# A change to a kernel

A Trainium2 kernel in raw Bass. Each change is traced through the code before it is run; then its result is given, and at the end why.

## The inputs

From the reference program:

~~~python
kernel_name = 'mk_decoder_preln_d1_seqx_r8_6a9439'
~~~

The reference program's inputs, by name, type and shape:

~~~text
x: float32 [4, 256, 128]
ctx_1024: float32 [4, 64, 128]
L0_attn_w_qkv: float32 [128, 384]
L0_attn_ln_w: float32 [128]
L0_attn_w_proj: float32 [128, 128]
L0_xattn_ln_gamma: float32 [128]
L0_xattn_ln_beta: float32 [128]
L0_xattn_w_q: float32 [128, 1024]
L0_xattn_w_kv: float32 [128, 2048]
L0_xattn_w_out: float32 [1024, 128]
L0_xattn_b_out: float32 [128]
L0_xattn_gate: float32 [1]
L0_ffn_router_w: float32 [16, 128]
L0_ffn_bias: float32 [16]
L0_ffn_gate_w: float32 [16, 128, 128]
L0_ffn_up_w: float32 [16, 128, 128]
L0_ffn_down_w: float32 [16, 128, 128]
L0_ffn_sh_gate_w: float32 [128, 256]
L0_ffn_sh_up_w: float32 [128, 256]
L0_ffn_sh_down_w: float32 [256, 128]
~~~

## The kernel

This version passes the check below. Parts that the changes do not touch are left out, as marked.

~~~python
from contextlib import ExitStack
import concourse.bass as bass
from concourse import mybir
F32 = mybir.dt.float32
F32R = mybir.dt.float32r
ALU = mybir.AluOpType
ACT = mybir.ActivationFunctionType
AX = mybir.AxisListType
P = 128
QUAD = 32
def decoder_layer(
    nc: bass.Bass,
# ... lines 13 to 33 left out
):
    B, T, D = x_in.shape
    NT = B * T // P
    TPB = T // P
    LS = 32
    HD = 8
    H1 = D // HD
    NR = 4
    NG = P // LS
    HR = H1 // NR
    VA = HR * (HD + 1)
    CTX = ctx_in.shape[1]
# ... lines 46 to 48 left out
    NPAIR = H2 // 2
    E, _, F = gate_w.shape
    NSH = sh_gate_w.shape[1] // F
    NE = E + NSH
    NGRP = 4
    EPG = E // NGRP
    TOPK = 4
# ... lines 56 to 61 stand in the diff
    assert D == P and F == P and CTX == 64 and HR == 4 and NR * QUAD == P and LS == QUAD
    with ExitStack() as ctx:
        def sb(name, shape, dt=F32):
            return ctx.enter_context(nc.sbuf_tensor(name, shape, dt))
        def sem(name):
            return ctx.enter_context(nc.semaphore(name))
        bank = [ctx.enter_context(nc.psum_tensor(f"bank{i}", [P, 512], F32)) for i in range(4, 8)]
        wide = ctx.enter_context(nc.psum_tensor("wide", [P, 4, 512], F32))
        bank = [wide[:, i, :] for i in range(4)] + [b[:, :] for b in bank]
        wqkv_sb = sb("wqkv_sb", [P, 3 * D])
        wproj_sb = sb("wproj_sb", [P, D])
        wq_sb = sb("wq_sb", [P, INNER])
        wkv_sb = sb("wkv_sb", [P, 2 * INNER])
        wout_sb = sb("wout_sb", [P, NPAIR, D])
        lnw_col = sb("lnw_col", [P, 1])
        gamma_col = sb("gamma_col", [P, 1])
        beta_col = sb("beta_col", [P, 1])
        row = sb("row", [1, D + E + 1])
        rowb = sb("rowb", [P, D + E + 1])
# ... lines 81 to 89 stand in the diff
        headsel = sb("headsel", [P, H1])
        hmask = sb("hmask", [P, HR])
        wq_col = sb("wq_col", [P, 1])
        half = sb("half", [P, 2])
        tgate = sb("tgate", [P, 1])
        bias_out = sb("bias_out", [P, D])
        x = sb("x", [P, NT, D])
        stats = sb("stats", [P, 3, 2, 6])
        mv = sb("mv", [P, 3, NT, 2])
        ve = sb("ve", [P, 3, NT, 1])
        rstd = sb("rstd", [P, 3, NT, 1])
        xn = sb("xn", [P, 3, 2, D])
        xnT = sb("xnT", [P, 2, P])
        sq = sb("sq", [P, 2, D])
# ... lines 104 to 106 left out
        qkn = sb("qkn", [P, 2, 2, D])
        qT = sb("qT", [P, 2, P])
        kbd = sb("kbd", [P, 2, NG, HR, LS])
        vbd = sb("vbd", [P, 3, NG, NR, HR, HD + 1])
        s1 = sb("s1", [P, 2, H1, LS])
        mx1 = sb("mx1", [P, 2, H1])
        p1 = sb("p1", [P, 2, H1 * LS])
        p1T = sb("p1T", [P, NR, P])
        rs1 = sb("rs1", [P, H1])
        yn = sb("yn", [P, H1, HD])
        yT = sb("yT", [P, P])
# ... lines 118 to 124 stand in the diff
        s2 = sb("s2", [P, H2, CTX])
        mx2 = sb("mx2", [P, 2, H2])
        p2 = sb("p2", [P, 3, H2, CTX])
        sum2 = sb("sum2", [P, 2, H2])
        rs2 = sb("rs2", [P, 2, H2])
        p2T = sb("p2T", [P, NPAIR, P])
        xb = sb("xb", [P, 2, D])
        x3T = sb("x3T", [P, 2, P])
        x3hi = sb("x3hi", [P, NT * P], F32R)
        x3lo = sb("x3lo", [P, NT * P], F32R)
        eneg = sb("eneg", [P, NT, E])
        score = sb("score", [P, NT, E])
        biased = sb("biased", [P, NT, E])
        r_a = sb("r_a", [P, NT, E])
        r_b = sb("r_b", [P, NT, E])
        r_c = sb("r_c", [P, NT, E])
        r_p = sb("r_p", [P, NT, NGRP, 2])
        r_q = sb("r_q", [P, NT, NGRP, 2])
        r_g = sb("r_g", [P, 6, NT, NGRP])
        cmp_a = sb("cmp_a", [P, NT, NGRP, NGRP])
        cmp_b = sb("cmp_b", [P, NT, NGRP, NGRP])
        lower = sb("lower", [P, NGRP, NGRP])
# ... lines 147 to 157 stand in the diff
        row_l = sem("row_loaded")
        rw_l = sem("router_loaded")
        ctx_l = sem("ctx_loaded")
        wq_l = sem("wq_loaded")
# ... lines 162 to 171 stand in the diff
        hm_r = sem("hmask_ready")
        rowb_r = sem("rowb_ready")
        tg_r = sem("tgate_ready")
        bo_r = sem("bias_out_ready")
        bn_s = [sem(f"bn{i}") for i in range(3)]
        mv_s = [sem(f"mv{i}") for i in range(3)]
        ve_s = [sem(f"ve{i}") for i in range(3)]
        rstd_s = [sem(f"rstd{i}") for i in range(3)]
        xn_s = [sem(f"xn{i}") for i in range(3)]
        xT_s = [sem(f"xT{i}") for i in range(3)]
# ... lines 182 to 208 left out
        f_copied = sem("fold_copied")
# ... lines 210 to 222 left out
        wsplit_hi = sem("w_hi")
        wsplit_lo = sem("w_lo")
        x3T_s = sem("x3T_copied")
        x3hi_s = sem("x3hi")
        x3lo_s = sem("x3lo")
# ... lines 228 to 231 left out
        route = sem("route_step")
        comb_s = sem("combine_ready")
        h_s = sem("h_done")
        u_s = sem("u_done")
        sil_s = sem("silu_done")
        g_s = sem("act_done")
        y_s = sem("down_done")
        acc_s = sem("accumulated")
        T1, QK, FOLD, PV = bank[4], bank[5], bank[6], bank[7]
# ... lines 241 to 262 stand in the diff
            sp.dma_start(ctx_sb[:, :, :], ctx_in.rearrange("(n c) s d -> (c s) n d", c=2)).then_inc(ctx_l, 16)
            sp.dma_start(lnw_col[:, :], ln_w.rearrange("(p o) -> p o", o=1)).then_inc(small_l, 16)
            sp.dma_start(gamma_col[:, :], gamma.rearrange("(p o) -> p o", o=1)).then_inc(small_l, 16)
            sp.dma_start(beta_col[:, :], beta.rearrange("(p o) -> p o", o=1)).then_inc(small_l, 16)
            sp.dma_start(row[:, 0:D], b_out.rearrange("(o d) -> o d", o=1)).then_inc(row_l, 16)
            sp.dma_start(row[:, D:D + E], router_bias.rearrange("(o d) -> o d", o=1)).then_inc(row_l, 16)
            sp.dma_start(row[:, D + E:D + E + 1], gate.rearrange("(o d) -> o d", o=1)).then_inc(row_l, 16)
            sp.dma_start(wq_sb[:, :], w_q).then_inc(wq_l, 16)
            sp.dma_start(wkv_sb[:, :], w_kv).then_inc(wkv_l, 16)
            sp.dma_start(wproj_sb[:, :], w_proj).then_inc(wproj_l, 16)
            sp.dma_start(wout_sb[:, :, :], w_out.rearrange("(j p) d -> p j d", p=P)).then_inc(wout_l, 16)
# ... lines 274 to 287 stand in the diff
                sp.dma_start(ot[t], x[:, t, :]).then_inc(stored, 16)
# ... lines 289 to 344 stand in the diff
                                   rs2[:, t % 2, :].unsqueeze(2).to_broadcast([P, H2, CTX]),
                                   ALU.mult).then_inc(pn2_s, 1)
            def add_bias(t):
                pool.wait_ge(res1_s, t + 1)
# ... lines 349 to 379 stand in the diff
                    sc.wait_ge(v_s, t - 1)
                sc.copy(xnT[:, t % 2, :], T1[:, 0:P]).then_inc(xnT_s, 1)
            def squares(t):
                sc.wait_ge(qk_s, t + 1)
                for n in range(2):
                    if t >= 1:
                        sc.wait_ge(ss_s, 2 * t)
                    sc.activation(sq[:, n, :], QK[:, n * D:(n + 1) * D], ACT.Square,
                                  accum_out=ss[:, t, n:n + 1]).then_inc(ss_s, 1)
            def scale_qk(t):
# ... lines 390 to 392 left out
                for n in range(2):
                    sc.activation(qkn[:, t % 2, n, :], QK[:, n * D:(n + 1) * D], ACT.Copy,
                                  scale=rqk[:, t, n:n + 1]).then_inc(qkn_s, 1)
# ... lines 396 to 402 stand in the diff
                    qs = slice(QUAD * h, QUAD * (h + 1))
                    sc.copy(vbd[qs, t % 3, :, :, h, 0:HD],
                            T1[qs, VCOL:VCOL + P].rearrange("p (g r d) -> p g r d", g=NG, r=NR)).then_inc(vbd_s, 1)
            def copy_qT(t):
# ... lines 407 to 411 left out
                sc.activation(qT[:, t % 2, :], T1[:, P:2 * P], ACT.Copy, scale=wq_col[:, :]).then_inc(qT_s, 1)
# ... lines 413 to 417 left out
            def copy_p1T(t):
# ... lines 419 to 421 left out
                sc.copy(p1T[:, :, :].rearrange("p r q -> p (r q)"), PV[:, :]).then_inc(p1Tc_s, 1)
            def copy_yT(t):
# ... lines 424 to 426 left out
                sc.copy(yT[:, :], PV[:, 2 * P:3 * P]).then_inc(yT_s, 1)
            def copy_fold(u):
                kind, j = u
                n = unit_no[u]
                sc.wait_ge(f_ready, n + 1)
                if kind == "ctx":
                    sc.copy(ctxT[:, :, :].rearrange("p b s -> p (b s)"), FOLD[:, 0:B * CTX]).then_inc(f_copied, 1)
                elif kind == "wq":
                    sc.activation(wqT[:, 4 * j:4 * j + 4, :].rearrange("p j d -> p (j d)"), FOLD[:, :], ACT.Copy,
# ... lines 436 to 446 stand in the diff
                    sc.copy(qk_fold[:, :, j, :], FOLD[:, :].rearrange("p (b s) -> p b s", b=B)).then_inc(f_copied, 1)
                else:
                    sc.activation(vo_fold[:, j, :, :].rearrange("p b d -> p (b d)"), FOLD[:, :], ACT.Copy,
                                  scale=tgate[:, :]).then_inc(f_copied, 1)
            def copy_xn2T(t):
                sc.wait_ge(xT_s[1], t + 1)
# ... lines 453 to 456 left out
                sc.activation(xn2T[:, t % 2, :], T1[:, 0:P], ACT.Identity, scale=gamma_col[:, :],
# ... lines 458 to 464 left out
            def copy_p2T(t):
                for n in range(2):
# ... lines 467 to 469 left out
                    sc.copy(p2T[:, 4 * n:4 * n + 4, :].rearrange("p j q -> p (j q)"), PT2[n]).then_inc(p2Tc_s, 1)
            def copy_x3T(t):
                sc.wait_ge(xT_s[2], t + 1)
                if t >= 2:
                    sc.wait_ge(x3lo_s, t - 1)
                    sc.wait_ge(lg_s, t - 1)
                sc.copy(x3T[:, t % 2, :], T1[:, P:2 * P]).then_inc(x3T_s, 1)
                sc.wait_ge(x3T_s, t + 1)
                sc.copy(x3hi[:, t * P:(t + 1) * P], x3T[:, t % 2, :]).then_inc(x3hi_s, 1)
# ... lines 479 to 485 stand in the diff
                if 2 <= i < NT + 2:
                    copy_p1T(i - 2)
                if i < NT:
# ... lines 489 to 494 stand in the diff
                for u in us[1:2]:
                    copy_fold(u)
                if i < NT:
# ... lines 498 to 506 left out
                if i == NT:
                    sc.wait_ge(rwT_p, 1)
                    sc.copy(rwT[:, :], T1[:, 3 * P:3 * P + E]).then_inc(rwT_s, 1)
# ... lines 510 to 514 left out
                    copy_x3T(i - NT - 4)
                if NT + 1 <= i < 2 * NT + 1:
# ... lines 517 to 527 stand in the diff
                dve.bn_stats(stats[:, n, t % 2, :], x[:, t, :]).then_inc(bn_s[n], 1)
                dve.wait_ge(bn_s[n], t + 1)
                dve.bn_aggr(mv[:, n, t, :], stats[:, n, t % 2, :]).then_inc(mv_s[n], 1)
            def norm_apply(n, t):
                dve.wait_ge(rstd_s[n], t + 1)
                if t >= 2:
                    dve.wait_ge(xT_s[n], t - 1)
                dve.tensor_scalar(xn[:, n, t % 2, :], x[:, t, :], mv[:, n, t, 0:1], rstd[:, n, t, :],
                                  ALU.subtract, ALU.mult).then_inc(xn_s[n], 1)
# ... lines 537 to 586 left out
            def softmax2_sum(t):
                dve.wait_ge(p2_s, t + 1)
                dve.tensor_reduce(sum2[:, t % 2, :], p2[:, t % 3, :, :], AX.X, ALU.add).then_inc(sum2_s, 1)
# ... lines 590 to 593 left out
            def residual2(t):
                dve.wait_ge(o2_s, t + 1)
                dve.wait_ge(xb_s, t + 1)
                dve.wait_ge(xn_s[1], t + 1)
                dve.tensor_tensor(x[:, t, :], OUT2[:, 0:D], xb[:, t % 2, :], ALU.add).then_inc(res2_s, 1)
            def split_x3(t):
                dve.wait_ge(x3hi_s, t + 1)
                dve.tensor_tensor(x3lo[:, t * P:(t + 1) * P], x3T[:, t % 2, :],
# ... lines 602 to 608 stand in the diff
                    dve.wait_ge(headsel_r, 2)
                    dve.tensor_reduce(hmask[:, :], headsel[:, :].rearrange("p (r h) -> p h r", r=NR), AX.X,
                                      ALU.add).then_inc(hm_r, 1)
                    dve.wait_ge(hm_r, 1)
                    dve.wait_ge(small_l, 48)
                    dve.tensor_scalar(hmask[:, :], hmask[:, :], lnw_col[:, :], None, ALU.mult).then_inc(hm_r, 1)
                    dve.tensor_scalar(wq_col[:, :], lnw_col[:, :], float(HD) ** -0.5, None, ALU.mult).then_inc(hm_r, 1)
# ... lines 616 to 622 left out
                if i + 1 < NT:
                    dve.wait_ge(x_in_s[i + 1], 16)
# ... lines 625 to 637 stand in the diff
                    softmax2_sum(i - NT - 2)
                if NT + 4 <= i < 2 * NT + 4:
# ... lines 640 to 644 left out
            step = [0]
            def then(ins):
# ... lines 647 to 740 stand in the diff
                pe.wait_ge(xn_s[n], t + 1)
                pe.transpose(dst, xn[:, n, t % 2, :], ident[:, :]).then_inc(xT_s[n], 1)
            def project_qkv(t):
# ... lines 744 to 748 left out
                pe.matmul(QK[:, 0:2 * D], xnT[:, t % 2, :], wqkv_sb[:, 0:2 * D], start=True, stop=True).then_inc(qk_s, 1)
            def project_v(t):
                for h in range(HR):
                    wv = wqkv_sb[:, 2 * D:3 * D].rearrange("p (r h d) -> p r h d", r=NR, h=HR)[:, :, h, :]
                    for g in range(NG):
# ... lines 754 to 796 left out
            def fold(u):
# ... lines 798 to 805 left out
                elif kind == "wq":
                    pe.wait_ge(wq_l, 16)
                    for m in range(4):
                        last = pe.transpose(FOLD[:, m * P:(m + 1) * P], wq_sb[:, (4 * j + m) * P:(4 * j + m + 1) * P],
                                            ident[:, :])
                elif kind == "kv":
                    pe.wait_ge(wkv_l, 16)
                    for m in range(2):
                        last = pe.matmul(FOLD[:, m * B * CTX:(m + 1) * B * CTX],
                                         wkv_sb[:, m * INNER + j * P:m * INNER + (j + 1) * P],
                                         ctxT[:, :, :].rearrange("p b s -> p (b s)"), start=True, stop=True)
                elif kind == "A":
                    last = pe.matmul(FOLD[:, :], wqT[:, j, :], k2[:, j % 2, :, :, :].rearrange("p b h s -> p (b h s)"),
                                     start=True, stop=True)
# ... lines 820 to 826 stand in the diff
                b = t // TPB
# ... lines 828 to 834 stand in the diff
                for n in range(2):
                    last = pe.matmul(wide[:, 2 * (t % 2) + n, :], xn2T[:, t % 2, :], fold_b[:, n * 512:(n + 1) * 512],
                                     start=True, stop=True)
                last.then_inc(S2_s, 1)
            def transpose_p2(t):
# ... lines 840 to 845 stand in the diff
                    last = pe.transpose(PT2[j // 4][:, (j % 4) * P:(j % 4 + 1) * P], p2[:, t % 3, 2 * j:2 * j + 2, :].rearrange("p h k -> p (h k)"),
                                        ident[:, :])
                last.then_inc(p2T_s, 1)
            def output2(t):
# ... lines 850 to 853 left out
                for j in range(NPAIR):
                    last = pe.matmul(OUT2[:, 0:D], p2T[:, j, :], vo_fold[:, j, b, :], start=(j == 0), stop=(j == NPAIR - 1))
                last.then_inc(o2_s, 1)
            def logits(t):
# ... lines 858 to 864 stand in the diff
                        pe.wait_ge(qT_s, i)
                    transpose_xn(0, i, T1[:, 0:P])
# ... lines 867 to 909 left out
                    transpose_xn(2, t, T1[:, P:2 * P])
                if NT + 3 <= i < 2 * NT + 3:
# ... lines 912 to 949 stand in the diff
        "L0_ffn_sh_down_w"]
def kernel(**inputs):
# ... lines 952 to 965 left out
~~~

## The check

Each version is built for the chip and then run in the instruction-level simulator with its race detector on. The run must end, and the outputs must be finite and agree with the reference within bounds. A version can fail by a data race, a semaphore race, a deadlock, NaN or inf, wrong values, a read of memory that it has not written, or a refusal by the build. The simulator fills memory that was never written with NaN and refuses most reads of bytes that still belong to an earlier tile. The race detector takes semaphore waits and drains, with what follows from them, as order. Queue order serves between TensorE's matmuls and transposes, except in the row-tile case below; on another engine it does not order a compute instruction's write after an earlier compute instruction's read, whatever the distance. It also counts as data races, when nothing orders them, two engines on one PSUM bank and 32-partition quadrant, reads included; two matmuls from different row tiles of one tiling mode into one bank and quadrant; and two Pool instructions in which different Q7 cores both read or both write the same 16 partitions, the cores being counted from each operand's start partition. A wait on an engine's compute instruction covers its earlier compute instructions. Most reads of SBUF or PSUM bytes last written under another tensor's name are refused, padding included.

## Change 1, to the kernel above

~~~diff
--- before.py
+++ after.py
@@ -56,6 +56,7 @@
     CHUNK = 512
     NCH = B * T // CHUNK
     TPC = CHUNK // P
+    RING = 4
     LN_EPS = 1e-5
     RMS_EPS = 1e-6
     NEG = -3.0e38
@@ -81,9 +82,9 @@
         rw_sb = sb("rw_sb", [E, D])
         rwT = sb("rwT", [P, E])
         ctx_sb = sb("ctx_sb", [P, 2, D])
-        gu_w = sb("gu_w", [P, 2, NE, F])
-        gu_hi = sb("gu_hi", [P, 2, NE, F], F32R)
-        gu_lo = sb("gu_lo", [P, 2, NE, F], F32R)
+        gu_w = sb("gu_w", [P, RING, 2, F])
+        gu_hi = sb("gu_hi", [P, RING, 2, F], F32R)
+        gu_lo = sb("gu_lo", [P, RING, 2, F], F32R)
         dn_w = sb("dn_w", [P, NE, D])
         ident = sb("ident", [P, P])
         causal = sb("causal", [P, LS])
@@ -118,7 +119,7 @@
         ctxT = sb("ctxT", [P, B, CTX])
         wqT = sb("wqT", [P, NPAIR, D])
         k2 = sb("k2", [P, 2, B, 2, CTX])
-        v2 = sb("v2", [P, 2, B, 2, CTX])
+        v2 = sb("v2", [P, NPAIR, B, 2, CTX])
         qk_fold = sb("qk_fold", [P, B, NPAIR, 2 * CTX])
         vo_fold = sb("vo_fold", [P, NPAIR, B, D])
         xn2T = sb("xn2T", [P, 2, P])
@@ -147,11 +148,12 @@
         top8 = sb("top8", [P, NT, 8])
         need = sb("need", [P, NT])
         wsum = sb("wsum", [P, NT])
-        combine = sb("combine", [P, NT, E])
-        ones_col = sb("ones_col", [P, 1])
-        spare = p2[:, :, :, :].rearrange("p b h k -> p (b h k)")
-        sil = spare[:, 0:2 * CHUNK].rearrange("p (b n) -> p b n", b=2)
-        act = spare[:, 2 * CHUNK:5 * CHUNK].rearrange("p (b n) -> p b n", b=3)
+        combine = sb("combine", [P, NT, NE])
+        zero_col = sb("zero_col", [P, 2])
+        keep = sb("keep", [P, NT, E])
+        nmean = sb("nmean", [P, 3, NT, 1])
+        sil = sb("sil", [P, 2, CHUNK])
+        act = sb("act", [P, 4, CHUNK])
         x_in_s = [sem(f"x_loaded{i}") for i in range(NT)]
         wqkv_l = sem("wqkv_loaded")
         small_l = sem("small_loaded")
@@ -162,10 +164,14 @@
         wkv_l = sem("wkv_loaded")
         wout_l = sem("wout_loaded")
         wproj_l = sem("wproj_loaded")
-        gu_l = [sem(f"gu_loaded{i}") for i in range(3)]
+        gu_l = [sem(f"gu_loaded{i}") for i in range(RING)]
         dn_l = sem("dn_loaded")
         stored = sem("stored")
         zeroed = sem("zeroed")
+        vbd_zero = sem("vbd_zeroed")
+        k2_zero = sem("k2_zeroed")
+        late_r = sem("late_constants")
+        nm_s = [sem(f"nmean{i}") for i in range(3)]
         ident_r = sem("ident_ready")
         const_r = sem("const_ready")
         headsel_r = sem("headsel_ready")
@@ -241,22 +247,29 @@
         VCOL, KCOL = 2 * P, 2 * D
         OUT2 = bank[5]
         PT2 = [bank[6], bank[7]]
-        order = list(range(E, NE)) + list(range(E))
-        chunks = [(e, c) for e in order for c in range(NCH)]
-        NK = len(chunks)
-        units = [("ctx", 0), ("wq", 0), ("wq", 1)]
-        for j in range(NPAIR):
-            units += [("kv", j), ("A", j), ("VW", j)]
+        NK = NE * NCH
+        PEEL = NSH * NCH
+        TURN = RING * NCH
+        TURNS = E // RING
+        units_at = {
+            0: [("ctx", 0), ("wq", 0)], 1: [("wq", 1), ("kv", 0), ("A", 0)], 2: [("kv", 1), ("A", 1)],
+            3: [("kv", 2), ("A", 2)], 4: [("kv", 3), ("A", 3)], 5: [("kv", 4), ("A", 4), ("kv", 5)],
+            6: [("A", 5), ("kv", 6), ("A", 6)], 7: [("kv", 7), ("A", 7)],
+            8: [("VW", 0), ("VW", 1), ("VW", 2)], 9: [("VW", 3), ("VW", 4), ("VW", 5)], 10: [("VW", 6), ("VW", 7)],
+        }
+        units = [u for i in sorted(units_at) for u in units_at[i]]
         unit_no = {u: n for n, u in enumerate(units)}
-        SKEW = 2
-        STEPS = NT + SKEW + 1
-        per_step = -(-len(units) // NT)
+        STEPS = 2 * NT + 4
         def units_of(i):
-            return units[i * per_step:(i + 1) * per_step] if i < NT else []
+            return units_at.get(i, [])
         block = ctx.enter_context(nc.Block())
         @block.sync
         def _(sp):
             xt = x_in.rearrange("b (n p) d -> (b n) p d", p=P)
+            def load_expert(e, slot):
+                ed = bass.ds(e, 1)
+                sp.dma_start(gu_w[:, slot, 0, :], gate_w[ed].rearrange("e d f -> (e d) f")).then_inc(gu_l[slot], 16)
+                sp.dma_start(gu_w[:, slot, 1, :], up_w[ed].rearrange("e d f -> (e d) f")).then_inc(gu_l[slot], 16)
             sp.dma_start(x[:, 0, :], xt[0]).then_inc(x_in_s[0], 16)
             sp.dma_start(wqkv_sb[:, :], w_qkv).then_inc(wqkv_l, 16)
             sp.dma_start(x[:, 1, :], xt[1]).then_inc(x_in_s[1], 16)
@@ -274,14 +287,20 @@
             for t in range(2, NT):
                 sp.dma_start(x[:, t, :], xt[t]).then_inc(x_in_s[t], 16)
             sp.dma_start(rw_sb[:, :], router_w).then_inc(rw_l, 16)
-            sp.dma_start(gu_w[:, 0, E:NE, :], sh_gate_w.rearrange("d (e f) -> d e f", f=F)).then_inc(gu_l[0], 16)
-            sp.dma_start(gu_w[:, 1, E:NE, :], sh_up_w.rearrange("d (e f) -> d e f", f=F)).then_inc(gu_l[0], 16)
-            for n in range(2):
-                es = slice(n * E // 2, (n + 1) * E // 2)
-                sp.dma_start(gu_w[:, 0, es, :], gate_w[es].rearrange("e d f -> d e f")).then_inc(gu_l[n + 1], 16)
-                sp.dma_start(gu_w[:, 1, es, :], up_w[es].rearrange("e d f -> d e f")).then_inc(gu_l[n + 1], 16)
-            sp.dma_start(dn_w[:, E:NE, :], sh_down_w.rearrange("(e f) d -> f e d", f=F)).then_inc(dn_l, 16)
-            sp.dma_start(dn_w[:, 0:E, :], down_w.rearrange("e f d -> f e d")).then_inc(dn_l, 16)
+            for n in range(NSH):
+                sp.dma_start(gu_w[:, n, 0, :], sh_gate_w[:, n * F:(n + 1) * F]).then_inc(gu_l[n], 16)
+                sp.dma_start(gu_w[:, n, 1, :], sh_up_w[:, n * F:(n + 1) * F]).then_inc(gu_l[n], 16)
+            for e in range(RING - NSH):
+                load_expert(e, NSH + e)
+            sp.dma_start(dn_w[:, 0:NSH, :], sh_down_w.rearrange("(e f) d -> f e d", f=F)).then_inc(dn_l, 16)
+            sp.dma_start(dn_w[:, NSH:NE, :], down_w.rearrange("e f d -> f e d")).then_inc(dn_l, 16)
+            with sp.Fori(0, TURNS - 1) as it:
+                for m in range(RING):
+                    sp.wait_ge(wsplit_lo, it * RING + (m + 1))
+                    load_expert(it * RING + (RING - NSH + m), m)
+            for n in range(TURNS * RING, NE):
+                sp.wait_ge(wsplit_lo, n - RING + 1)
+                load_expert(n - NSH, n % RING)
             ot = out.rearrange("b (n p) d -> (b n) p d", p=P)
             for t in range(NT):
                 sp.wait_ge(acc_s, NT * (NE - 1) + t + 1)
@@ -289,56 +308,63 @@
             sp.wait_ge(stored, 16 * NT)
         @block.gpsimd
         def _(pool):
+            def norm_scale(n, t, scale, eps):
+                pool.wait_ge(mv_s[n], t + 1)
+                pool.tensor_scalar(ve[:, n, t, :], mv[:, n, t, 1:2], scale, eps, ALU.mult, ALU.add).then_inc(ve_s[n], 1)
+                pool.wait_ge(ve_s[n], t + 1)
+                pool.tensor_tensor(rstd[:, n, t, :], ve[:, n, t, :], half[:, 0:1], ALU.pow).then_inc(rstd_s[n], 1)
+            def norm_whole(n, t, scale, eps):
+                norm_scale(n, t, scale, eps)
+                pool.tensor_scalar(nmean[:, n, t, :], mv[:, n, t, 0:1], -1.0, 0.0, ALU.mult, ALU.add).then_inc(nm_s[n], 1)
+                pool.wait_ge(rstd_s[n], t + 1)
+                pool.wait_ge(nm_s[n], t + 1)
+                if t >= 2:
+                    pool.wait_ge(xT_s[n], t - 1)
+                pool.tensor_scalar(xn[:, n, t % 2, :], x[:, t, :], nmean[:, n, t, :], rstd[:, n, t, :],
+                                   ALU.add, ALU.mult).then_inc(xn_s[n], 1)
+            pool.memset(half[:, :], -0.5).then_inc(zeroed, 1)
             pool.memset(ident[:, :], 0.0).then_inc(zeroed, 1)
-            pool.memset(half[:, :], -0.5).then_inc(zeroed, 1)
             pool.memset(causal[:, :], 0.0).then_inc(zeroed, 1)
             pool.memset(headsel[:, :], 1.0).then_inc(zeroed, 1)
             pool.memset(lower[:, :, :], 1.0).then_inc(zeroed, 1)
-            pool.memset(vbd[:, :, :, :, :, :], 0.0).then_inc(zeroed, 1)
-            pool.memset(k2[:, :, :, :, :], 0.0).then_inc(zeroed, 1)
-            pool.memset(v2[:, :, :, :, :], 0.0).then_inc(zeroed, 1)
-            pool.memset(ones_col[:, :], 1.0).then_inc(zeroed, 1)
-            pool.wait_ge(zeroed, 9)
+            pool.memset(combine[:, :, 0:NSH], 1.0).then_inc(zeroed, 1)
+            pool.memset(keep[:, :, :], 1.0).then_inc(zeroed, 1)
+            pool.memset(zero_col[:, :], 0.0).then_inc(zeroed, 1)
+            pool.wait_ge(zeroed, 8)
             pool.affine_select(out=ident[:, :], in_=ident[:, :], compare_op=ALU.not_equal, fill=1.0, base=0,
                                pattern=[[-1, P]], channel_multiplier=1).then_inc(ident_r, 1)
-            pool.wait_ge(ident_r, 1)
+            norm_scale(0, 0, 1.0, LN_EPS)
+            pool.affine_select(out=headsel[:, :], in_=headsel[:, :], compare_op=ALU.is_ge, fill=0.0, base=0,
+                               pattern=[[-HD, H1]], channel_multiplier=1).then_inc(headsel_r, 1)
+            pool.wait_ge(headsel_r, 1)
+            pool.affine_select(out=headsel[:, :], in_=headsel[:, :], compare_op=ALU.is_ge, fill=0.0, base=HD - 1,
+                               pattern=[[HD, H1]], channel_multiplier=-1).then_inc(headsel_r, 1)
+            pool.wait_ge(headsel_r, 2)
             for g in range(NG):
                 q = causal[QUAD * g:QUAD * (g + 1), :]
                 pool.affine_select(out=q, in_=q, compare_op=ALU.is_ge, fill=NEG, base=0,
                                    pattern=[[-1, LS]], channel_multiplier=1).then_inc(const_r, 1)
                 pool.wait_ge(const_r, g + 1)
-            for h in range(HR):
-                pool.memset(vbd[QUAD * h:QUAD * (h + 1), :, :, :, h, HD:HD + 1], 1.0).then_inc(const_r, 1)
-                pool.wait_ge(const_r, NG + h + 1)
-            pool.affine_select(out=lower[:, :, :], in_=lower[:, :, :], compare_op=ALU.is_gt, fill=0.0, base=0,
-                               pattern=[[1, NGRP], [-1, NGRP]], channel_multiplier=0).then_inc(const_r, 1)
-            pool.affine_select(out=headsel[:, :], in_=headsel[:, :], compare_op=ALU.is_ge, fill=0.0, base=0,
-                               pattern=[[-HD, H1]], channel_multiplier=1).then_inc(headsel_r, 1)
-            pool.wait_ge(headsel_r, 1)
-            pool.affine_select(out=headsel[:, :], in_=headsel[:, :], compare_op=ALU.is_ge, fill=0.0, base=HD - 1,
-                               pattern=[[HD, H1]], channel_multiplier=-1).then_inc(headsel_r, 1)
-            pool.wait_ge(row_l, 48)
-            pool.partition_broadcast(rowb[:, :], row[:, :], P).then_inc(rowb_r, 1)
-            def rsqrt_var(n, t, scale, eps):
-                pool.wait_ge(mv_s[n], t + 1)
-                pool.tensor_scalar(ve[:, n, t, :], mv[:, n, t, 1:2], scale, eps, ALU.mult, ALU.add).then_inc(ve_s[n], 1)
-                pool.wait_ge(ve_s[n], t + 1)
-                pool.tensor_tensor(rstd[:, n, t, :], ve[:, n, t, :], half[:, 0:1], ALU.pow).then_inc(rstd_s[n], 1)
+            def late_constants():
+                pool.affine_select(out=lower[:, :, :], in_=lower[:, :, :], compare_op=ALU.is_gt, fill=0.0, base=0,
+                                   pattern=[[1, NGRP], [-1, NGRP]], channel_multiplier=0).then_inc(late_r, 1)
+                pool.memset(keep[:, :, 0:1], 0.0).then_inc(late_r, 1)
+                pool.memset(k2[:, :, :, :, :], 0.0).then_inc(k2_zero, 1)
+                pool.memset(v2[:, :, :, :, :], 0.0).then_inc(k2_zero, 1)
+                pool.wait_ge(row_l, 48)
+                pool.partition_broadcast(rowb[:, :], row[:, :], P).then_inc(rowb_r, 1)
             def rms(t):
                 pool.wait_ge(ss_s, 2 * (t + 1))
                 pool.tensor_scalar(ms[:, t, :], ss[:, t, :], 1.0 / D, RMS_EPS, ALU.mult, ALU.add).then_inc(ms_s, 1)
                 pool.wait_ge(ms_s, t + 1)
                 pool.tensor_tensor(rqk[:, t, :], ms[:, t, :], half[:, :], ALU.pow).then_inc(rqk_s, 1)
-            split = [0]
-            def split_weights(n):
-                for e in order[split[0]:split[0] + n]:
-                    part = 0 if e >= E else 1 + e // (E // 2)
-                    pool.wait_ge(gu_l[part], 32)
-                    pool.tensor_copy(gu_hi[:, :, e, :], gu_w[:, :, e, :]).then_inc(wsplit_hi, 1)
-                    pool.wait_ge(wsplit_hi, split[0] + 1)
-                    pool.tensor_tensor(gu_lo[:, :, e, :], gu_w[:, :, e, :], gu_hi[:, :, e, :].bitcast(F32),
-                                       ALU.subtract).then_inc(wsplit_lo, 1)
-                    split[0] += 1
+            def split_weights(n, slot, turn):
+                pool.wait_ge(gu_l[slot], turn * 32 + 32)
+                pool.tensor_tensor(gu_hi[:, slot, :, :], gu_w[:, slot, :, :],
+                                   zero_col[:, :].unsqueeze(2).to_broadcast([P, 2, F]), ALU.add).then_inc(wsplit_hi, 1)
+                pool.wait_ge(wsplit_hi, n + 1)
+                pool.tensor_tensor(gu_lo[:, slot, :, :], gu_w[:, slot, :, :], gu_hi[:, slot, :, :].bitcast(F32),
+                                   ALU.subtract).then_inc(wsplit_lo, 1)
             def norm_p2(t):
                 pool.wait_ge(rs2_s, t + 1)
                 pool.tensor_tensor(p2[:, t % 3, :, :], p2[:, t % 3, :, :],
@@ -349,31 +375,40 @@
                 if t >= 2:
                     pool.wait_ge(res2_s, t - 1)
                 pool.tensor_tensor(xb[:, t % 2, :], x[:, t, :], bias_out[:, :], ALU.add).then_inc(xb_s, 1)
-            rsqrt_var(0, 0, 1.0, LN_EPS)
-            for i in range(2 * STEPS):
+            for i in range(STEPS):
                 if i < NT:
+                    if i == 0:
+                        late_constants()
                     rms(i)
-                if i + 1 < NT:
-                    rsqrt_var(0, i + 1, 1.0, LN_EPS)
-                    if i == 1:
+                    if i == 2:
                         pool.wait_ge(tg_r, 1)
                         pool.tensor_scalar(bias_out[:, :], rowb[:, 0:D], tgate[:, :], None, ALU.mult).then_inc(bo_r, 1)
                         pool.wait_ge(bo_r, 1)
-                if 3 <= i < NT + 3:
-                    split_weights(2)
+                if i + 1 < NT:
+                    norm_scale(0, i + 1, 1.0, LN_EPS)
+                if 3 <= i < 3 + RING:
+                    split_weights(i - 3, i - 3, 0)
+                if NT <= i < 2 * NT:
+                    norm_whole(1, i - NT, 1.0 + LN_EPS, LN_EPS * LN_EPS)
                 if NT + 4 <= i < 2 * NT + 4:
-                    rsqrt_var(2, i - NT - 4, 1.0, LN_EPS)
-                if NT <= i < 2 * NT:
-                    rsqrt_var(1, i - NT, 1.0 + LN_EPS, LN_EPS * LN_EPS)
+                    norm_whole(2, i - NT - 4, 1.0, LN_EPS)
                 if NT + 2 <= i < 2 * NT + 2:
                     norm_p2(i - NT - 2)
                 if NT + 2 <= i < 2 * NT + 2:
                     add_bias(i - NT - 2)
-            split_weights(NE - split[0])
+            with pool.Fori(0, TURNS - 1) as it:
+                for m in range(RING):
+                    n = it * RING + (RING + m)
+                    pool.wait_ge(u_s, it * TURN + NCH * (m + 1))
+                    split_weights(n, m, it + 1)
+            for n in range(TURNS * RING, NE):
+                pool.wait_ge(u_s, NCH * (n - RING + 1))
+                split_weights(n, n % RING, n // RING)
         @block.scalar
         def _(sc):
-            sc.wait_ge(rowb_r, 1)
-            sc.activation(tgate[:, :], rowb[:, D + E:D + E + 1], ACT.Tanh).then_inc(tg_r, 1)
+            def gate_tanh():
+                sc.wait_ge(rowb_r, 1)
+                sc.activation(tgate[:, :], rowb[:, D + E:D + E + 1], ACT.Tanh).then_inc(tg_r, 1)
             def copy_xnT(t):
                 sc.wait_ge(xT_s[0], t + 1)
                 if t >= 2:
@@ -396,7 +431,7 @@
             def copy_v(t):
                 sc.wait_ge(v_s, t + 1)
                 if t == 0:
-                    sc.wait_ge(const_r, NG + HR)
+                    sc.wait_ge(vbd_zero, 1 + HR)
                 if t >= 3:
                     sc.wait_ge(y1_s, t - 2)
                 for h in range(HR):
@@ -436,11 +471,11 @@
                                   scale=float(DH) ** -0.5).then_inc(f_copied, 1)
                 elif kind == "kv":
                     if j == 0:
-                        sc.wait_ge(zeroed, 9)
+                        sc.wait_ge(k2_zero, 2)
                     for m, dst in enumerate((k2, v2)):
                         for h in range(2):
                             hs = slice(DH * h, DH * (h + 1))
-                            last = sc.copy(dst[hs, j % 2, :, h, :],
+                            last = sc.copy(dst[hs, j % 2 if m == 0 else j, :, h, :],
                                            FOLD[hs, m * B * CTX:(m + 1) * B * CTX].rearrange("p (b s) -> p b s", b=B))
                     last.then_inc(f_copied, 1)
                 elif kind == "A":
@@ -479,7 +514,7 @@
             def exp_logits(t):
                 sc.wait_ge(lg_s, t + 1)
                 sc.activation(eneg[:, t, :], T1[:, 2 * P:2 * P + E], ACT.Exp, scale=-1.0).then_inc(eneg_s, 1)
-            for i in range(2 * STEPS):
+            for i in range(STEPS):
                 us = units_of(i)
                 if i < NT:
                     copy_xnT(i)
@@ -489,6 +524,8 @@
                     squares(i)
                 for u in us[0:1]:
                     copy_fold(u)
+                if i == 1:
+                    gate_tanh()
                 if i < NT:
                     copy_v(i)
                     scale_qk(i)
@@ -517,11 +554,16 @@
                     exp2(i - NT - 1)
                 if NT + 4 <= i < 2 * NT + 4:
                     exp_logits(i - NT - 4)
-            for k, (e, c) in enumerate(chunks):
+            def silu(k, j):
                 sc.wait_ge(h_s, k + 1)
-                if k >= 2:
+                if j >= 2:
                     sc.wait_ge(g_s, k - 1)
-                sc.activation(sil[:, k % 2, :], bank[k % 2], ACT.Silu).then_inc(sil_s, 1)
+                sc.activation(sil[:, j % 2, :], bank[j % 2], ACT.Silu).then_inc(sil_s, 1)
+            for k in range(PEEL):
+                silu(k, k)
+            with sc.Fori(0, TURNS) as it:
+                for j in range(PEEL, PEEL + TURN):
+                    silu(it * TURN + j, j)
         @block.vector
         def _(dve):
             def norm_stats(n, t):
@@ -602,7 +644,11 @@
                                   x3hi[:, t * P:(t + 1) * P].bitcast(F32), ALU.subtract).then_inc(x3lo_s, 1)
             dve.wait_ge(x_in_s[0], 16)
             norm_stats(0, 0)
-            for i in range(2 * STEPS):
+            dve.memset(vbd[:, :, :, :, :, :], 0.0).then_inc(vbd_zero, 1)
+            dve.wait_ge(vbd_zero, 1)
+            for h in range(HR):
+                dve.memset(vbd[QUAD * h:QUAD * (h + 1), :, :, :, h, HD:HD + 1], 1.0).then_inc(vbd_zero, 1)
+            for i in range(STEPS):
                 if i < NT:
                     norm_apply(0, i)
                 if i == 0:
@@ -625,13 +671,9 @@
                     norm_stats(0, i + 1)
                 if 2 <= i < NT + 2:
                     residual1(i - 2)
-                if NT <= i < 2 * NT:
-                    norm_apply(1, i - NT)
                 if NT - 1 <= i < 2 * NT - 1:
                     dve.wait_ge(res1_s, i - NT + 2)
                     norm_stats(1, i - NT + 1)
-                if NT + 4 <= i < 2 * NT + 4:
-                    norm_apply(2, i - NT - 4)
                 if NT + 1 <= i < 2 * NT + 1:
                     softmax2_max(i - NT - 1)
                 if NT + 2 <= i < 2 * NT + 2:
@@ -647,94 +689,101 @@
                 step[0] += 1
                 ins.then_inc(route, 1)
                 dve.wait_ge(route, step[0])
-            def routing():
-                ev, gv = [P, NT, E], [P, NT, NGRP]
+            ev = [P, NT, E]
+            gg = [P, NT, NGRP, NGRP]
+            gmax, gmin, lmax, gs, rank, gsel = (r_g[:, n, :, :] for n in range(6))
+            by_group = "p t (g a) -> p t g a"
+            def group_scores():
                 dve.wait_ge(eneg_s, NT)
+                dve.wait_ge(late_r, 2)
                 then(dve.tensor_scalar(r_a[:, :, :], eneg[:, :, :], 1.0, None, ALU.add))
                 then(dve.reciprocal(score[:, :, :], r_a[:, :, :]))
                 then(dve.tensor_tensor(biased[:, :, :], score[:, :, :],
                                        rowb[:, D:D + E].unsqueeze(1).to_broadcast(ev), ALU.add))
-                quad = biased[:, :, :].rearrange("p t (g a b) -> p t g a b", g=NGRP, a=2)
-                v_hi = r_p[:, :, :, :]
-                v_lo = r_q[:, :, :, :]
                 pairs = biased[:, :, :].rearrange("p t (g a b) -> p (t g) a b", g=NGRP, a=2)
-                hi3 = r_p[:, :, :, :].rearrange("p t g a -> p (t g) a")
-                lo3 = r_q[:, :, :, :].rearrange("p t g a -> p (t g) a")
-                then(dve.tensor_tensor(hi3, pairs[:, :, :, 0], pairs[:, :, :, 1], ALU.max))
-                then(dve.tensor_tensor(lo3, pairs[:, :, :, 0], pairs[:, :, :, 1], ALU.min))
-                gmax, gmin, lmax, gs, rank, gsel = (r_g[:, n, :, :] for n in range(6))
-                then(dve.tensor_tensor(gmax, r_p[:, :, :, 0], r_p[:, :, :, 1], ALU.max))
-                then(dve.tensor_tensor(gmin, r_p[:, :, :, 0], r_p[:, :, :, 1], ALU.min))
+                hi = r_p[:, :, :, :].rearrange("p t g a -> p (t g) a")
+                lo = r_q[:, :, :, :].rearrange("p t g a -> p (t g) a")
+                dve.tensor_tensor(hi, pairs[:, :, :, 0], pairs[:, :, :, 1], ALU.max).then_inc(route, 1)
+                step[0] += 1
+                then(dve.tensor_tensor(lo, pairs[:, :, :, 0], pairs[:, :, :, 1], ALU.min))
+                dve.tensor_tensor(gmax, r_p[:, :, :, 0], r_p[:, :, :, 1], ALU.max).then_inc(route, 1)
+                dve.tensor_tensor(gmin, r_p[:, :, :, 0], r_p[:, :, :, 1], ALU.min).then_inc(route, 1)
+                step[0] += 2
                 then(dve.tensor_tensor(lmax, r_q[:, :, :, 0], r_q[:, :, :, 1], ALU.max))
                 then(dve.tensor_tensor(lmax, lmax, gmin, ALU.max))
                 then(dve.tensor_tensor(gs, gmax, lmax, ALU.add))
-                gg = [P, NT, NGRP, NGRP]
+            def choose_groups():
                 other = gs.unsqueeze(2).to_broadcast(gg)
                 own = gs.unsqueeze(3).to_broadcast(gg)
+                dve.tensor_tensor(cmp_b[:, :, :, :], other, own, ALU.is_gt).then_inc(route, 1)
+                step[0] += 1
                 then(dve.tensor_tensor(cmp_a[:, :, :, :], other, own, ALU.is_equal))
                 then(dve.tensor_tensor(cmp_a[:, :, :, :], cmp_a[:, :, :, :],
                                        lower[:, :, :].unsqueeze(1).to_broadcast(gg), ALU.mult))
-                then(dve.tensor_tensor(cmp_b[:, :, :, :], other, own, ALU.is_gt))
                 then(dve.tensor_tensor(cmp_a[:, :, :, :], cmp_a[:, :, :, :], cmp_b[:, :, :, :], ALU.add))
                 then(dve.tensor_reduce(rank, cmp_a[:, :, :, :], AX.X, ALU.add))
                 then(dve.tensor_scalar(gsel, rank, 1.5, None, ALU.is_lt))
                 gsel_e = gsel.unsqueeze(3).to_broadcast([P, NT, NGRP, EPG])
-                by_group = "p t (g a) -> p t g a"
-                then(dve.tensor_tensor(r_a[:, :, :].rearrange(by_group, g=NGRP),
-                                       biased[:, :, :].rearrange(by_group, g=NGRP), gsel_e, ALU.mult))
+                masked = r_a[:, :, :].rearrange(by_group, g=NGRP)
+                then(dve.tensor_tensor(masked, biased[:, :, :].rearrange(by_group, g=NGRP), gsel_e, ALU.mult))
                 then(dve.tensor_scalar(gsel, gsel, -1.0, None, ALU.add))
-                then(dve.tensor_tensor(r_a[:, :, :].rearrange(by_group, g=NGRP),
-                                       r_a[:, :, :].rearrange(by_group, g=NGRP), gsel_e, ALU.add))
+                then(dve.tensor_tensor(masked, masked, gsel_e, ALU.add))
+            def choose_experts():
                 for t in range(NT):
-                    last = dve.max(top8[:, t, :], r_a[:, t, :])
-                then(last)
+                    dve.max(top8[:, t, :], r_a[:, t, :]).then_inc(route, 1)
+                step[0] += NT
+                dve.wait_ge(route, step[0])
                 least = top8[:, :, TOPK - 1:TOPK].to_broadcast(ev)
-                then(dve.tensor_tensor(r_b[:, :, :], r_a[:, :, :], least, ALU.is_gt))
-                then(dve.tensor_reduce(need[:, :], r_b[:, :, :], AX.X, ALU.add))
-                then(dve.tensor_scalar(need[:, :], need[:, :], -1.0, TOPK + 0.5, ALU.mult, ALU.add))
-                then(dve.tensor_tensor(r_a[:, :, :], r_a[:, :, :], least, ALU.is_equal))
-                src, dst = r_a, r_c
-                then(dve.tensor_copy(biased[:, :, :], r_a[:, :, :]))
-                n = 1
-                while n < E:
-                    dve.tensor_copy(dst[:, :, 0:n], src[:, :, 0:n]).then_inc(route, 1)
-                    step[0] += 1
-                    then(dve.tensor_tensor(dst[:, :, n:E], src[:, :, n:E], src[:, :, 0:E - n], ALU.add))
-                    src, dst = dst, src
-                    n *= 2
-                then(dve.tensor_tensor(dst[:, :, :], src[:, :, :], need[:, :].unsqueeze(2).to_broadcast(ev), ALU.is_lt))
-                then(dve.tensor_tensor(dst[:, :, :], dst[:, :, :], biased[:, :, :], ALU.mult))
-                then(dve.tensor_tensor(r_b[:, :, :], r_b[:, :, :], dst[:, :, :], ALU.add))
+                dve.tensor_tensor(r_b[:, :, :], r_a[:, :, :], least, ALU.is_gt).then_inc(route, 1)
+                step[0] += 1
+                then(dve.tensor_tensor(biased[:, :, :], r_a[:, :, :], least, ALU.is_equal))
+                dve.tensor_reduce(need[:, :], r_b[:, :, :], AX.X, ALU.add).then_inc(route, 1)
+                step[0] += 1
+                then(dve.tensor_tensor_scan(r_c[:, :, :].rearrange("p t e -> p (t e)"),
+                                            keep[:, :, :].rearrange("p t e -> p (t e)"),
+                                            biased[:, :, :].rearrange("p t e -> p (t e)"), 0.0, ALU.mult, ALU.add))
+                then(dve.tensor_tensor(r_c[:, :, :], r_c[:, :, :], need[:, :].unsqueeze(2).to_broadcast(ev), ALU.add))
+            def expert_weights():
+                then(dve.tensor_scalar(r_c[:, :, :], r_c[:, :, :], TOPK + 0.5, None, ALU.is_lt))
+                then(dve.tensor_tensor(r_c[:, :, :], r_c[:, :, :], biased[:, :, :], ALU.mult))
+                then(dve.tensor_tensor(r_b[:, :, :], r_b[:, :, :], r_c[:, :, :], ALU.add))
                 then(dve.tensor_tensor(r_b[:, :, :], r_b[:, :, :], score[:, :, :], ALU.mult))
                 then(dve.tensor_reduce(wsum[:, :], r_b[:, :, :], AX.X, ALU.add))
                 then(dve.tensor_scalar(wsum[:, :], wsum[:, :], 1e-20, None, ALU.add))
                 then(dve.reciprocal(wsum[:, :], wsum[:, :]))
                 then(dve.tensor_scalar(wsum[:, :], wsum[:, :], 2.5, None, ALU.mult))
-                dve.tensor_tensor(combine[:, :, :], r_b[:, :, :], wsum[:, :].unsqueeze(2).to_broadcast(ev),
+                dve.tensor_tensor(combine[:, :, NSH:NE], r_b[:, :, :], wsum[:, :].unsqueeze(2).to_broadcast(ev),
                                   ALU.mult).then_inc(comb_s, 1)
-                dve.wait_ge(comb_s, 1)
-            def multiply(k):
+            def multiply(k, j):
                 dve.wait_ge(sil_s, k + 1)
                 dve.wait_ge(u_s, k + 1)
-                if k >= 3:
-                    dve.wait_ge(y_s, k - 2)
-                dve.tensor_tensor(act[:, k % 3, :], sil[:, k % 2, :], bank[2 + k % 2], ALU.mult).then_inc(g_s, 1)
-            def accumulate(k):
-                e, c = chunks[k]
+                if j >= 4:
+                    dve.wait_ge(y_s, k - 3)
+                dve.tensor_tensor(act[:, j % 4, :], sil[:, j % 2, :], bank[2 + j % 2], ALU.mult).then_inc(g_s, 1)
+            def accumulate(k, j, n):
+                c = j % NCH
                 dve.wait_ge(y_s, k + 1)
-                if k >= NCH:
-                    dve.wait_ge(acc_s, TPC * (k - NCH + 1))
-                for n in range(TPC):
-                    t = c * TPC + n
-                    w = combine[:, t, e:e + 1] if e < E else ones_col[:, :]
-                    dve.scalar_tensor_tensor(out=x[:, t, :], in0=bank[4 + k % 2][:, n * D:(n + 1) * D], scalar=w,
-                                             in1=x[:, t, :], op0=ALU.mult, op1=ALU.add).then_inc(acc_s, 1)
-            routing()
-            for k in range(NK + 2):
-                if k < NK:
-                    multiply(k)
+                if j >= NCH:
+                    dve.wait_ge(acc_s, k * TPC - (NCH - 1) * TPC)
+                for m in range(TPC):
+                    t = c * TPC + m
+                    dve.scalar_tensor_tensor(out=x[:, t, :], in0=bank[4 + j % 2][:, m * D:(m + 1) * D],
+                                             scalar=combine[:, t, bass.ds(n, 1)], in1=x[:, t, :],
+                                             op0=ALU.mult, op1=ALU.add).then_inc(acc_s, 1)
+            parts = (group_scores, choose_groups, choose_experts, expert_weights)
+            dve.wait_ge(zeroed, 8)
+            for k in range(PEEL):
+                multiply(k, k)
                 if k >= 2:
-                    accumulate(k - 2)
+                    accumulate(k - 2, k - 2, (k - 2) // NCH)
+                parts[k]()
+            dve.wait_ge(comb_s, 1)
+            with dve.Fori(0, TURNS) as it:
+                for j in range(PEEL, PEEL + TURN):
+                    multiply(it * TURN + j, j)
+                    accumulate(it * TURN + (j - 2), j - 2, it * RING + (j - 2) // NCH)
+            for k in range(NK - 2, NK):
+                accumulate(k, k, k // NCH)
         @block.tensor
         def _(pe):
             def transpose_xn(n, t, dst):
@@ -820,7 +869,7 @@
                 else:
                     pe.wait_ge(wout_l, 16)
                     for b in range(B):
-                        last = pe.matmul(FOLD[:, b * D:(b + 1) * D], v2[:, j % 2, b, :, :].rearrange("p h s -> p (h s)"),
+                        last = pe.matmul(FOLD[:, b * D:(b + 1) * D], v2[:, j, b, :, :].rearrange("p h s -> p (h s)"),
                                          wout_sb[:, j, :], start=True, stop=True)
                 last.then_inc(f_ready, 1)
             def scores2(t):
@@ -828,7 +877,7 @@
                 pe.wait_ge(xn2T_s, t + 1)
                 if t == 0:
                     pe.wait_ge(sm1_s, NT)
-                    pe.wait_ge(f_copied, len(units))
+                    pe.wait_ge(f_copied, unit_no[("A", NPAIR - 1)] + 1)
                 if t >= 2:
                     pe.wait_ge(sub2_s, t - 1)
                 fold_b = qk_fold[:, b, :, :].rearrange("p j s -> p (j s)")
@@ -840,6 +889,7 @@
                 pe.wait_ge(pn2_s, t + 1)
                 if t == 0:
                     pe.wait_ge(res1_s, NT)
+                    pe.wait_ge(f_copied, len(units))
                 if t >= 1:
                     pe.wait_ge(p2Tc_s, 2 * t)
                 for j in range(NPAIR):
@@ -858,7 +908,7 @@
                 pe.wait_ge(x3T_s, t + 1)
                 pe.matmul(T1[:, 2 * P:2 * P + E], x3T[:, t % 2, :], rwT[:, :], start=True, stop=True).then_inc(lg_s, 1)
             pe.wait_ge(ident_r, 1)
-            for i in range(2 * STEPS):
+            for i in range(STEPS):
                 us = units_of(i)
                 if i < NT:
                     if i >= 1:
@@ -912,38 +962,43 @@
                     output2(i - NT - 3)
                 if NT + 4 <= i < 2 * NT + 4:
                     logits(i - NT - 4)
-            def gate_up(k):
-                e, c = chunks[k]
-                pe.wait_ge(wsplit_lo, order.index(e) + 1)
-                pe.wait_ge(wsplit_hi, order.index(e) + 1)
-                pe.wait_ge(x3lo_s, TPC * (c + 1))
-                if k == 0:
+            def gate_up(k, j, n):
+                c = j % NCH
+                slot = (j // NCH) % RING
+                pe.wait_ge(wsplit_lo, n + 1)
+                if j < NCH:
+                    pe.wait_ge(x3lo_s, TPC * (c + 1))
+                if j == 0:
                     pe.wait_ge(sub2_s, NT)
-                if k >= 2:
+                if j >= 2:
                     pe.wait_ge(g_s, k - 1)
                 cols = slice(c * CHUNK, (c + 1) * CHUNK)
-                for m, (dst, done) in enumerate(((bank[k % 2], h_s), (bank[2 + k % 2], u_s))):
-                    pe.matmul(dst, gu_lo[:, m, e, :], x3hi[:, cols], start=True, stop=False)
-                    pe.matmul(dst, gu_hi[:, m, e, :], x3lo[:, cols], start=False, stop=False)
-                    pe.matmul(dst, gu_hi[:, m, e, :], x3hi[:, cols], start=False, stop=True).then_inc(done, 1)
-            def down(k):
-                e, c = chunks[k]
+                for m, (dst, done) in enumerate(((bank[j % 2], h_s), (bank[2 + j % 2], u_s))):
+                    pe.matmul(dst, gu_lo[:, slot, m, :], x3hi[:, cols], start=True, stop=False)
+                    pe.matmul(dst, gu_hi[:, slot, m, :], x3lo[:, cols], start=False, stop=False)
+                    pe.matmul(dst, gu_hi[:, slot, m, :], x3hi[:, cols], start=False, stop=True).then_inc(done, 1)
+            def down(k, j, n):
                 pe.wait_ge(g_s, k + 1)
-                if k == 0:
+                if j == 0:
                     pe.wait_ge(dn_l, 32)
                     pe.wait_ge(eneg_s, NT)
                     pe.wait_ge(res2_s, NT)
+                if j >= 2:
+                    pe.wait_ge(acc_s, k * TPC - TPC)
+                for m in range(TPC):
+                    last = pe.matmul(bank[4 + j % 2][:, m * D:(m + 1) * D], act[:, j % 4, m * P:(m + 1) * P],
+                                     dn_w[:, bass.ds(n, 1), :].rearrange("p o d -> p (o d)"), start=True, stop=True)
+                last.then_inc(y_s, 1)
+            for k in range(PEEL):
+                gate_up(k, k, k // NCH)
                 if k >= 2:
-                    pe.wait_ge(acc_s, TPC * (k - 1))
-                for n in range(TPC):
-                    last = pe.matmul(bank[4 + k % 2][:, n * D:(n + 1) * D], act[:, k % 3, n * P:(n + 1) * P],
-                                     dn_w[:, e, :], start=True, stop=True)
-                last.then_inc(y_s, 1)
-            for k in range(NK + 2):
-                if k < NK:
-                    gate_up(k)
-                if k >= 2:
-                    down(k - 2)
+                    down(k - 2, k - 2, (k - 2) // NCH)
+            with pe.Fori(0, TURNS) as it:
+                for j in range(PEEL, PEEL + TURN):
+                    gate_up(it * TURN + j, j, it * RING + j // NCH)
+                    down(it * TURN + (j - 2), j - 2, it * RING + (j - 2) // NCH)
+            for k in range(NK - 2, NK):
+                down(k, k, k // NCH)
 _INS = ["x", "ctx_1024", "L0_attn_w_qkv", "L0_attn_ln_w", "L0_attn_w_proj", "L0_xattn_ln_gamma", "L0_xattn_ln_beta",
         "L0_xattn_w_q", "L0_xattn_w_kv", "L0_xattn_w_out", "L0_xattn_b_out", "L0_xattn_gate", "L0_ffn_router_w",
         "L0_ffn_bias", "L0_ffn_gate_w", "L0_ffn_up_w", "L0_ffn_down_w", "L0_ffn_sh_gate_w", "L0_ffn_sh_up_w",
~~~

### Trace

1. The diff in order.
- `RING = 4`. `gu_w/gu_hi/gu_lo` become `[P, RING, 2, F]`, and `v2` gets `NPAIR` slots.
- `combine` becomes `NE` wide. `zero_col`, `keep` and `nmean` are new. `sil` and `act` leave the `p2` alias.
- New semaphores: `vbd_zero`, `k2_zero`, `late_r`, `nm_s`; `gu_l` has four.
- `units_at` is a table and `STEPS = 2*NT + 4`.
- sync: ring loads with `Fori`.
- gpsimd: constants reordered, `norm_whole` for norms 1 and 2, ring splits.
- scalar: `gate_tanh` at step 1, silu in a loop.
- vector: `vbd` memsets, norm_apply 1 and 2 removed, routing cut into four parts, loop.
- tensor: `v2[:, j]`, changed `f_copied` waits, loop.

2. Sizes. `B*2*CTX` fills a 512-column bank, so B=4. The four `parts[k]` need PEEL=4. With NSH=2 and NCH=2, NT=8. Groups of 2x2 give E=16, NE=18, TURNS=4, TURN=8, NK=36. Space: three `gu` buffers go from 55296 to 12288 bytes; `v2` adds 12288, and `sil` plus `act` add 12288. Total use falls.

3. Start-up on Pool. Eight memsets precede `wait_ge(zeroed, 8)`: half, ident, causal, headsel, lower, combine, keep, zero_col. Could `norm_scale(0, 0)` hang? It needs `mv_s[0]`, which vector produces before its memsets. The causal selects start at partitions 32, 64 and 96, so different Q7 cores touch the same partitions as full-width neighbours. `wait_ge(headsel_r, 2)` drains the earlier ones and `wait_ge(const_r, g + 1)` each quad. Closed. Waiters on `const_r` other than the changed one are not printed.

4. `vbd`: zero, `wait_ge(vbd_zero, 1)`, four ones memsets, and scalar waits `1 + HR`. `k2/v2`: both memsets increment `k2_zero`, and kv 0 waits 2. `tgate`: the broadcast is in Pool step 0, scalar waits `rowb_r` at step 1, Pool waits `tg_r` at step 2. No cycle. The VW copy reads `tgate` at step 8. Pool's wait on `tg_r` precedes `norm_scale(0, 3)`, whose result reaches scalar through `rstd_s`, `xn_s` and `xT_s`, so the order holds.

5. Fold units. kv5 now stands one step ahead of A5. It overwrites `k2` slot 1, read by A3; its copy waits `f_ready` of kv5, and TensorE order puts A3 before it. kv6 overwrites slot 0 after A4. VW units read `v2[:, j]`, eight separate slots. `scores2` waits for A7, the last unit before the VWs, and needs only `qk_fold`. `vo_fold` is covered by `wait_ge(f_copied, len(units))` in `transpose_p2(0)`, ahead of `output2(0)`. That wait also protects FOLD, which is PT2[0]. Whether PE issues the step-10 folds ahead of `transpose_p2(0)` lies in unprinted lines; scalar's printed fold loops are unconditional.

6. Norms 1 and 2 on Pool. `mv_s[n] >= t+1` follows bn_stats, which follows `res1_s` for norm 1. `nmean` and `rstd` are waited, and xn slot reuse waits `xT_s[n] >= t-1`. Does vector overwrite x while Pool reads it? `residual2` has `wait_ge(xn_s[1], t + 1)` and `wait_ge(xb_s, t + 1)`. For norm 2, `accumulate` follows y_s, down, gate_up and `x3lo_s >= 4(c+1)`, which depends on xn_s[2]. Closed.

7. Removing norm_apply 1 and 2 removes the `rstd_s` waits of norms 1 and 2 from vector. `bn_stats(t)` writes `stats[:, n, t % 2]`, read by `bn_aggr(t-2)`, and vector queue order does not settle a write after a read. In between, `dve.wait_ge(bn_s[n], t)` of call t-1 waits on a later instruction than aggr(t-2), which covers it.

8. STEPS=20: the last stage acts for i < 2*NT+4 = 20, so step 19 is included. `norm_whole(2, t)` needs statistics from a vector step before its own. The removed `norm_apply(2, i-NT-4)` already depended on that at the same step, so the statistics sit earlier in the queue.

9. Ring loads. Initially slots 0,1 are shared and 2,3 are experts 0,1. sync it=0, m=0 waits `wsplit_lo >= 1` and loads expert 2 (n=4) in slot 0. Last trip it=2, m=3 waits 12 and loads expert 13 (n=15). The tail waits 13 and 14 and loads 14 and 15. Pool waits 32(turn+1): slot 0 at n=16 waits 160, five pairs. Both DMAs of a pair must land, and no next pair is issued before the split, so counts cannot mix.

10. Splits. n=4 waits `u_s >= 2`, the two chunks of n=0. n=11 (it=1, m=3) waits 8+8=16, which finishes n=7. n=16 waits 26, which finishes n=12. The last up matmul follows all earlier matmuls, which the Trainium skill's TensorE page says complete in program order. PE waits only on `wsplit_lo`; Pool waited on hi before lo. The add of `zero_col` broadcasts to `[P, 2, F]`, is legal SBUF work on Pool, and still rounds into F32R.

11. Expert loop, it=0, j=4: gate_up(4, n=2) uses slot 2, banks 0 and 2. down(2) uses bank 4, n=1, with `acc_s >= 4`, chunk 0 accumulated. multiply(4) uses act slot 0 and waits `y_s >= 1`, down(0). accumulate(2) waits `acc_s >= 4`. Middle, it=2, j=7: k=23, n=11, slot 3. Last, it=3, j=11: k=35, n=17, slot 1; the tail does 34 and 35. All modulo indices agree because TURN=8. The first store waits 8*17+1=137, the first tile of k=34. down(k-2) needs accumulate(k-4), already queued ahead of multiply(k), so no cycle appears. Banks 4 and 5 wait `eneg_s` and `res2_s` at NT.

12. Routing. Instructions that skip `then` add to `step[0]`, and the next `then` waits for the sum. hi/lo, gmax/gmin, cmp_b/cmp_a and r_b/biased pairs write different buffers. eight `max` calls add 8. The scan gives state = keep*state + equal, reset where e=0. Inclusive count plus greater-count below 4.5 equals the old test. `lower` and `keep` come after `late_r` 2. `rowb` reaches vector through scalar's `rowb_r` wait and `eneg_s`. Shared columns of `combine` come from the Pool memset, behind `zeroed` 8. Expert columns are first read by accumulate(4), after `comb_s` 1.

13. Dynamic slices `bass.ds(n, 1)` step only free dimensions or DRAM. The scalar is `[P, 1]` and the stationary/moving shapes stay 128 wide.

14. No fault is found in the printed lines. The riskiest new access is Pool rewriting `gu_hi/gu_lo` slots under PE, closed by `pool.wait_ge(u_s, it * TURN + NCH * (m + 1))`. Residual doubt sits in unprinted `const_r` waits and PE fold placement. The forecast is a pass.

Verdict before the run: it passes the check (chance of passing: 81 in 100).

### Result

The version passed the check.

## Why change 1 passed

A near version deadlocked:

~~~text
DeadlockException: Deadlock detected!
simulate(): machine quiescent with 16 timeline(s) still parked — deadlock:
  Core 0: PE waits for ACT, ACT waits for PE.
  The program has branches, so an instruction said to be still to come may never run.
  Core 0: PE is stuck at I-2537 (Matmult, kernel.py:885): fold_copied (Sem182) is 22 and must be >= 27. ACT I-820 (Activation, kernel.py:484) would add 1, but comes 2 instructions after I-817, where ACT is stuck; 4 more instructions would add to it.
[cut]
~~~

From that version to this one:

~~~diff
--- before.py
+++ after.py
@@ -878,5 +878,5 @@
                 if t == 0:
                     pe.wait_ge(sm1_s, NT)
-                    pe.wait_ge(f_copied, len(units))
+                    pe.wait_ge(f_copied, unit_no[("A", NPAIR - 1)] + 1)
                 if t >= 2:
                     pe.wait_ge(sub2_s, t - 1)
@@ -890,4 +890,5 @@
                 if t == 0:
                     pe.wait_ge(res1_s, NT)
+                    pe.wait_ge(f_copied, len(units))
                 if t >= 1:
                     pe.wait_ge(p2Tc_s, 2 * t)
~~~

The tightest place is the fold schedule running into second attention. `units_at` holds 27 units. After step 7 nineteen are done, ending with `("A", 7)`; step 8 brings the total to 22, step 9 to 25 and step 10 to 27. `scores2` reads only `qk_fold`, so `unit_no[("A", NPAIR - 1)] + 1`, which is 19, is enough. The eight VW units fill `vo_fold`, first read in `output2`; `pe.wait_ge(f_copied, len(units))` in `transpose_p2(0)` comes before that. The same wait frees FOLD, which is `bank[6]` and also `PT2[0]`.

The near version demanded all 27 in `scores2(0)`. Its message shows PE held there with `fold_copied` at 22. I-820 and "4 more instructions" would supply the missing five, but they lie past ACT's stuck point I-817, and "ACT waits for PE". The five are the VW units of steps 9 and 10. PE likely issues their matmuls after `scores2(0)`, which at NT=8 falls in step 8; those call sites are left out. The deciding rule comes from the code and the message: an in-order engine must not wait for a count that needs its own later instructions. Splitting the wait removes that cycle.

On a chip. No chip run of this version is shown, and a pass in the simulator leaves that open.

The trace in hindsight. The forecast was right. Step 5 decided it: 19 units before `scores2`, all 27 before `transpose_p2(0)`. It did not ask whether the full wait could have stood in `scores2`, and step 14 ranked the Pool ring riskier; the near run points to the fold wait. The ring, accumulation and `combine` counts recount correctly.

Step 5's placement of PE folds, step 8's place of the third norm's statistics and step 3's other `const_r` waiters rested on left-out lines. The pass settles all three for the simulator. Step 2 inferred NT=8 and the other sizes rather than reading them; 22 at the stuck wait agrees with NT=8.

To carry over. When work is spread over later steps of a software pipeline, count for each semaphore wait how many increments the waiting engine has already made possible, and wait only for the units that the next read or overwrite needs.
